# A change to a kernel

A Trainium2 kernel in Tile for eight cores. Each change is traced through the code before it is run; then its result is given, and at the end why.

## The inputs

From the reference program:

~~~python
kernel_name = 'mk_recurrent_d1_jaxref_r4_e8a0e9'
~~~

The reference program's inputs, by name, type and shape, before any split over the cores:

~~~text
L0_attn_x: bfloat16 [16, 512, 256]
L0_attn_w_in: bfloat16 [768, 256]
L0_attn_b_in: bfloat16 [768]
L0_attn_w_out: bfloat16 [256, 256]
L0_attn_b_out: bfloat16 [256]
L0_ffn_gate_w: bfloat16 [8, 256]
L0_ffn_w_gate: bfloat16 [8, 128, 256]
L0_ffn_w_up: bfloat16 [8, 128, 256]
L0_ffn_w_down: bfloat16 [8, 256, 128]
~~~

## The kernel

This version passes the check below. Parts that the changes do not touch are left out, as marked.

~~~python
from concourse import mybir, masks, bass
from concourse.libnrt import get_dma_mask_from_physical, logical_to_physical_core_id, PhysicalAddress
CORE = ("core_a", "core_b", "hbm")
BF = mybir.dt.bfloat16
F32 = mybir.dt.float32
ALU = mybir.AluOpType
ACT = mybir.ActivationFunctionType
AX = mybir.AxisListType
SYNC = mybir.DependencyInfo(mybir.DependencyClass.Sync, mybir.DependencyReason.DATA)
FULL = 128 * 128
NT = 15
def input_shard_spec():
    return {"L0_attn_x": (CORE, None, None), "L0_ffn_w_gate": (CORE, None, None),
            "L0_ffn_w_up": (CORE, None, None), "L0_ffn_w_down": (CORE, None, None)}
def kernel(tc, ins, outs):
    nc = tc.nc
    x, out = ins["L0_attn_x"], outs[0]
    xv = x.rearrange("b (t p) d -> p (b t) d", p=128)
    ov = out.rearrange("(r b) (t p) d -> p r (b t) d", p=128, b=2)
    from contextlib import ExitStack
    with ExitStack() as es:
        const = es.enter_context(tc.sbuf_pool(name="const", bufs=1))
        work = es.enter_context(tc.sbuf_pool(name="work", bufs=2))
        ppool = es.enter_context(tc.sbuf_pool(name="pp", bufs=4))
        psA = es.enter_context(tc.psum_pool(name="psA", bufs=2))
        psB = es.enter_context(tc.psum_pool(name="psB", bufs=2))
        psM = es.enter_context(tc.psum_pool(name="psM", bufs=2))
        xs = const.tile([128, 8, 256], BF, name="xs")
        win_n = const.tile([128, 6, 256], BF, name="win_n")
        wiv = ins["L0_attn_w_in"].rearrange("(e p) d -> p e d", p=128)
        gw_n = const.tile([8, 256], BF, name="gw_n")
        we_n = const.tile([128, 6, 128], BF, name="we_n")
        wout_n = const.tile([128, 2, 256], BF, name="wout_n")
        bq_n = const.tile([128, 2], BF, name="bq_n")
        bv_n = const.tile([128, 2], BF, name="bv_n")
        bo_n = const.tile([1, 256], BF, name="bo_n")
# ... lines 37 to 49 left out
        ident = const.tile([128, 128], BF, name="ident")
        masks.make_identity(nc, ident[:])
        shift = const.tile([128, 1], F32, name="shift")
        nc.vector.memset(shift[:], -64.0)
        ones = const.tile([128, 128], BF, name="ones")
        nc.vector.memset(ones[:], 1.0)
        mV = const.tile([128, 4], F32, name="mV")
        it = const.tile([128, 8], F32, name="it")
        nc.gpsimd.iota(it[:], [[1, 8]], base=-8, channel_multiplier=0, allow_small_or_imprecise_dtypes=True)
        pidx = const.tile([128, 1], mybir.dt.int32, name="pidx")
        nc.gpsimd.iota(pidx[:], [[0, 1]], base=0, channel_multiplier=1)
        hidx = const.tile([128, 1], mybir.dt.int32, name="hidx")
        nc.vector.tensor_scalar(hidx[:], pidx[:], 4, 3, ALU.logical_shift_right, ALU.bitwise_and)
        hf = const.tile([128, 1], F32, name="hf")
# ... lines 64 to 66 left out
        keep = const.tile([128, 2, 128], BF, name="keep")
        nc.gpsimd.affine_select(keep[:, 0, :], ones[:], pattern=[[1, 128]], compare_op=ALU.is_ge, fill=0.0, base=0, channel_multiplier=-1)
        nc.gpsimd.affine_select(keep[:, 1, :], ones[:], pattern=[[-1, 128]], compare_op=ALU.is_ge, fill=0.0, base=0, channel_multiplier=1)
        utri = const.tile([128, 128], BF, name="utri")
        nc.gpsimd.affine_select(utri[:], ones[:], pattern=[[1, 128]], compare_op=ALU.is_gt, fill=0.0, base=0, channel_multiplier=-1)
        k128 = const.tile([128, 8], F32, name="k128")
        nc.gpsimd.iota(k128[:], [[128, 8]], base=0, channel_multiplier=0, allow_small_or_imprecise_dtypes=True)
        jidx = const.tile([128, NT], F32, name="jidx")
        nc.gpsimd.iota(jidx[:], [[1, NT]], base=0, channel_multiplier=0, allow_small_or_imprecise_dtypes=True)
        ltri = const.tile([128, 8, 8], F32, name="ltri")
        nc.gpsimd.memset(ltri[:], 1.0)
        nc.gpsimd.affine_select(ltri[:], ltri[:], pattern=[[1, 8], [-1, 8]], compare_op=ALU.is_gt, fill=0.0, base=0, channel_multiplier=0)
        xd = nc.dram_tensor("xd", [NT * 128, 256], BF)
        yd = nc.dram_tensor("yd", [NT * 128, 256], BF)
        zt = const.tile([128, 256], BF, name="zt")
        nc.gpsimd.memset(zt[:], 0.0)
        zero_xd = nc.gpsimd.dma_start(out=xd.rearrange("(j p) d -> p j d", p=128), in_=zt[:].unsqueeze(1).to_broadcast([128, NT, 256]))
        front = [0]
        def wtile(shape, dt):
            front[0] += 1
            if front[0] % 2 and "moe" not in stored:
                return psM.tile(shape, dt, tag="w", name="wm")
            return psB.tile(shape, dt, tag="w", name="wb")
        stored = {}
        deferred = []
        def defer(f):
            if slots[0]:
                deferred.append(f)
            else:
                f()
        slots = [False]
        def evac(dst, src):
            nc.vector.tensor_copy(dst, src)
        stats = const.tile([128, 8, 6], F32, name="stats")
        mv = const.tile([128, 8, 2], F32, name="mv")
        rstd = const.tile([128, 8], F32, name="rstd")
        ve = const.tile([128, 8], F32, name="ve")
        mh = const.tile([128, 8], F32, name="mh")
        nc.vector.memset(mh[:], -0.5)
        xn = const.tile([128, 8, 256], BF, name="xn")
        xT = const.tile([128, 2, 8, 128], BF, name="xT")
        xnT = const.tile([128, 2, 8, 128], BF, name="xnT")
        def tposes(dst, src, p, copy):
            ps = wtile([128, 2, 2, 128], BF)
            for j in range(2):
                for dk in range(2):
                    nc.tensor.transpose(ps[:, dk, j, :], src[:, 2 * p + j, dk * 128:(dk + 1) * 128], ident[:])
            if copy is evac:
                evac(dst[:, :, 2 * p:2 * p + 2, :], ps[:])
            else:
                defer(lambda: copy(dst[:, :, 2 * p:2 * p + 2, :], ps[:]))
        def stats_of(p):
            ts = slice(2 * p, 2 * p + 2)
            for t in range(2 * p, 2 * p + 2):
                nc.vector.bn_stats(stats[:, t, :], xs[:, t, :])
            for t in range(2 * p, 2 * p + 2):
                nc.vector.bn_aggr(mv[:, t, :], stats[:, t, :])
            nc.vector.tensor_scalar(ve[:, ts], mv[:, ts, 1], 1e-5, None, ALU.add)
            nc.gpsimd.tensor_tensor(rstd[:, ts], ve[:, ts], mh[:, ts], ALU.pow)
        normed = set()
        def normalise(p):
            if p in normed:
                return
            normed.add(p)
            for t in range(2 * p, 2 * p + 2):
                nc.vector.tensor_scalar(xn[:, t, :], xs[:, t, :], mv[:, t, 0:1], rstd[:, t:t + 1], ALU.subtract, ALU.mult)
        def norm(p):
            normalise(p)
            tposes(xnT, xn, p, nc.scalar.copy if p < 2 else evac)
        def norm_w(t):
            if t in (4, 6):
                normalise(t // 2)
            xweight(t)
        winT = const.tile([128, 2, 6, 128], BF, name="winT")
        woT = const.tile([128, 2, 2, 128], BF, name="woT")
        bq = const.tile([128, 2], F32, name="bq")
        qT = const.tile([128, 2, 1024], BF, name="qT")
        kX = const.tile([128, 4, 2, 1024], BF, name="kX")
        v1 = const.tile([128, 8, 16, 17], BF, name="v1")
        nc.gpsimd.memset(v1[:, :, :, 16:17], 1.0)
        co = const.tile([128, 256], BF, name="co")
        def win_qk():
            ps = wtile([128, 2, 4, 128], BF)
            for e in (0, 2, 1, 3):
                for dk in range(2):
                    nc.tensor.transpose(ps[:, dk, e, :], win_n[:, e, dk * 128:(dk + 1) * 128], ident[:])
            nc.scalar.copy(winT[:, :, 0:4, :], ps[:])
        def win_vo():
            ps = wtile([128, 2, 4, 128], BF)
            for e in range(2):
                for dk in range(2):
                    nc.tensor.transpose(ps[:, dk, e, :], win_n[:, 4 + e, dk * 128:(dk + 1) * 128], ident[:])
                    nc.tensor.transpose(ps[:, dk, 2 + e, :], wout_n[:, e, dk * 128:(dk + 1) * 128], ident[:])
            defer(lambda: (nc.scalar.copy(winT[:, :, 4:6, :], ps[:, :, 0:2, :]), nc.scalar.copy(woT[:], ps[:, :, 2:4, :])))
        kfull = const.tile([128, 2, 1024], BF, name="kfull")
        def kproj(p, et):
            sl = slice(256 * p, 256 * p + 256)
            ps = wtile([128, 256], F32)
            for dk in range(2):
                nc.tensor.matmul(ps[:], winT[:, dk, 2 + et, :], xnT[:, dk, 2 * p:2 * p + 2, :], start=dk == 0, stop=dk == 1)
            def out(copy):
                copy(kfull[:, et, sl], ps[:])
                for v in range(4):
                    nc.vector.tensor_scalar(kX[:, v, et, sl], kfull[:, et, sl], mV[:, v:v + 1], None, ALU.mult)
            if p < 2:
                defer(lambda: out(nc.scalar.copy))
            else:
                out(nc.vector.tensor_copy)
        def qproj(p, et):
            sl = slice(256 * p, 256 * p + 256)
            pq = wtile([128, 256], F32)
            for dk in range(2):
                nc.tensor.matmul(pq[:], winT[:, dk, et, :], xnT[:, dk, 2 * p:2 * p + 2, :], start=dk == 0, stop=dk == 1)
            if p < 2:
                defer(lambda: nc.scalar.activation(qT[:, et, sl], pq[:], ACT.Identity, bias=bq[:, et:et + 1]))
            else:
                nc.vector.tensor_scalar(qT[:, et, sl], pq[:], bq[:, et:et + 1], None, ALU.add)
        def qk(p, et):
            kproj(p, et)
            qproj(p, et)
        def vproj(p):
            t = 2 * p
            ps = wtile([128, 2, 256], F32)
            for j in range(2):
                for dk in range(2):
                    nc.tensor.matmul(ps[:, j, :], xnT[:, dk, t + j, :], winT[:, dk, 4:6, :], start=dk == 0, stop=dk == 1)
            src = ps[:].rearrange("p j (h c) -> p j h c", c=16)
            if p < 2:
                defer(lambda: nc.scalar.copy(v1[:, t:t + 2, :, 0:16], src))
            else:
                evac(v1[:, t:t + 2, :, 0:16], src)
        nc.gpsimd.memset(co[:], 0.0)
        def co_row():
            ps = wtile([1, 256], F32)
            for dk in range(2):
                nc.tensor.matmul(ps[:], bv_n[:, dk:dk + 1], woT[:, dk, :, :], start=dk == 0, stop=False)
            nc.tensor.matmul(ps[:], ones[0:1, 0:1], bo_n[:], start=False, stop=True)
            nc.vector.tensor_copy(co[0:1, :], ps[:])
        xw = const.tile([128, 8, 256], BF, name="xw")
        rw = const.tile([128, 8], F32, name="rw")
        slot = const.tile([128, 8], mybir.dt.uint32, name="slot")
        eid = const.tile([128, NT], mybir.dt.int32, name="eid")
        R8 = [128, 8, 8]
        gwT = const.tile([128, 2, 8], BF, name="gwT")
        def gw_t():
            psg = wtile([128, 2, 8], BF)
            for dk in range(2):
                nc.tensor.transpose(psg[:, dk, :], gw_n[:, dk * 128:(dk + 1) * 128], ident[0:8, 0:8])
            evac(gwT[:], psg[:])
        def routing():
# ... lines 217 to 222 left out
            G = const.tile([128, 8], F32, name="G")
            nc.vector.tensor_copy(G[:], lg[:, 8, :])
            yield 0
            L = const.tile(R8, F32, name="L")
            nc.vector.tensor_tensor(L[:], G[:].unsqueeze(1).to_broadcast(R8), mv[:, :, 0:1].to_broadcast(R8), ALU.mult)
            nc.vector.tensor_tensor(L[:], lg[:, 0:8, :], L[:], ALU.subtract)
            top = const.tile([128, 8], F32, name="top")
            nc.vector.tensor_reduce(top[:], L[:], AX.X, ALU.max)
            eq = const.tile(R8, F32, name="eq")
            nc.vector.tensor_tensor(eq[:], L[:], top[:].unsqueeze(2).to_broadcast(R8), ALU.is_equal)
            nc.vector.tensor_tensor(eq[:], eq[:], it[:].unsqueeze(1).to_broadcast(R8), ALU.mult)
            first = const.tile([128, 8], F32, name="first")
            nc.vector.tensor_reduce(first[:], eq[:], AX.X, ALU.min)
            oh = const.tile(R8, BF, name="oh")
# ... lines 237 to 246 left out
            z = const.tile([128, 8], F32, name="z")
# ... lines 248 to 251 left out
            tot = const.tile([128, 8], F32, name="tot")
            nc.vector.tensor_copy(tot[:], rk[:, 8, :])
            tmp = const.tile(R8, F32, name="tmp")
            nc.vector.tensor_tensor(tmp[:], tot[:].unsqueeze(2).to_broadcast(R8), k128[:].unsqueeze(1).to_broadcast(R8), ALU.is_gt)
            ce = const.tile([128, 8], F32, name="ce")
            nc.vector.tensor_reduce(ce[:], tmp[:], AX.X, ALU.add)
            nc.vector.tensor_tensor(tmp[:], ltri[:], ce[:].unsqueeze(1).to_broadcast(R8), ALU.mult)
            be = const.tile([128, 8], F32, name="be")
            nc.vector.tensor_reduce(be[:], tmp[:], AX.X, ALU.add)
            b128 = const.tile([128, 8], F32, name="b128")
            nc.vector.tensor_scalar(b128[:], be[:], 128.0, None, ALU.mult)
            tmp2 = const.tile(R8, F32, name="tmp2")
            nc.vector.tensor_tensor(tmp2[:], rk[:, 0:8, :], b128[:].unsqueeze(1).to_broadcast(R8), ALU.add)
            nc.vector.tensor_tensor(tmp2[:], tmp2[:], oh[:], ALU.mult)
            sf = const.tile([128, 8], F32, name="sf")
# ... lines 267 to 270 left out
            tmp3 = const.tile(R15, F32, name="tmp3")
            nc.vector.tensor_tensor(tmp3[:], jidx[:].unsqueeze(2).to_broadcast(R15), be[:].unsqueeze(1).to_broadcast(R15), ALU.is_ge)
            ef = const.tile([128, NT], F32, name="ef")
# ... lines 274 to 276 left out
        def xweight(t):
            nc.vector.tensor_scalar(xw[:, t, :], xn[:, t, :], rw[:, t:t + 1], None, ALU.mult)
        def scatter(t):
            i = nc.gpsimd.indirect_dma_start(out=xd[:, :], out_offset=bass.IndirectOffsetOnAxis(ap=slot[:, t:t + 1], axis=0), in_=xw[:, t, :], in_offset=None)
            for p in scat:
                tc.declare_no_dep(i.ins, p.ins.name, reason="slots are unique")
            scat.append(i)
        wmine = const.tile([128, 768], BF, name="wmine")
        wall = const.tile([128, 8, 768], BF, name="wall")
        def wexp():
            ps = wtile([128, 6, 128], BF)
            for i in range(6):
                nc.tensor.transpose(ps[:, i, :], we_n[:, i, :], ident[:])
            def share():
                nc.scalar.copy(wmine[:].rearrange("p (i c) -> p i c", c=128), ps[:])
                with tc.collective(replica_groups=[list(range(8))], shared_outs=[wall[:]], sems=1) as cc:
                    cc.remote_dma_broadcast_einops(wall[:], wmine[:], remote_sem=cc.sems[0], repeat="R p f -> S p R f")
                    cc.wait_inc(cc.sems[0], 16, acquire=[wall[:]])
            defer(share)
        xsrt = const.tile([128, NT, 256], BF, name="xsrt")
        ysil = const.tile([128, NT, 256], BF, name="ysil")
        gt = const.tile([128, 8, 256], BF, name="gt")
        groups = [(0, 4), (4, 8), (8, 12), (12, 15)]
        regs = {}
        def moe_load():
            for g0, g1 in groups:
                ld = nc.sync.dma_start(out=xsrt[:, g0:g1, :], in_=xd[g0 * 128:g1 * 128, :].rearrange("(j p) d -> p j d", p=128))
                for p in scat:
                    tc.add_manual_dep(ld.ins, p.ins.name, SYNC, reason="sorted rows")
            _, vals = nc.values_load_multi_w_load_instructions(eid[0:1, 0:NT], engines=[mybir.EngineType.PE], min_val=0, max_val=7,
                                                               skip_runtime_bounds_check_because="clamped to 0..7 above")
            for j in range(NT):
                regs[j] = vals[j]
        pairs = [(j, min(j + 2, NT)) for j in range(0, NT, 2)]
        live = {}
        def moe_t(p):
            g0, g1 = pairs[p]
            n = g1 - g0
            ps = psB.tile([128, 2, 2, 128], BF, tag="w", name="wt")
            for j in range(n):
                for dk in range(2):
                    nc.tensor.transpose(ps[:, dk, j, :], xsrt[:, g0 + j, dk * 128:(dk + 1) * 128], ident[:])
            xsT = live[p, "x"] = work.tile([128, 2, 2, 128], BF, tag="xsT", name="xsT")
            evac(xsT[:, :, 0:n, :], ps[:, :, 0:n, :])
        def moe_gu(p):
            g0, g1 = pairs[p]
            gu = live[p, "gu"] = psM.tile([128, 2, 2, 128], F32, tag="w", name="gu")
            xsT = live.pop((p, "x"))
            for j in range(g1 - g0):
                for i in range(2):
                    for dk in range(2):
                        o = 256 * i + 128 * dk
                        nc.tensor.matmul(gu[:, i, j, :], wall[:, bass.ds(regs[g0 + j], 1), o:o + 128], xsT[:, dk, j, :], start=dk == 0, stop=dk == 1)
        def moe_h(p):
            g0, g1 = pairs[p]
            n = g1 - g0
            gu = live.pop((p, "gu"))
            th = work.tile([128, 2, 128], F32, tag="th")
            nc.scalar.activation(th[:, 0:n, :], gu[:, 0, 0:n, :], ACT.Tanh, scale=0.5)
            hh = live[p, "h"] = work.tile([128, 2, 128], BF, tag="hh", bufs=3, name="hh")
            nc.vector.scalar_tensor_tensor(th[:, 0:n, :], th[:, 0:n, :], 1.0, gu[:, 0, 0:n, :], ALU.add, ALU.mult)
            nc.vector.tensor_tensor(hh[:, 0:n, :], th[:, 0:n, :], gu[:, 1, 0:n, :], ALU.mult)
        def moe_y(p):
            g0, g1 = pairs[p]
            hh = live.pop((p, "h"))
            yp = live[p, "y"] = psM.tile([128, 2, 256], F32, tag="w", name="yp")
            for j in range(g1 - g0):
                nc.tensor.matmul(yp[:, j, :], hh[:, j, :], wall[:, bass.ds(regs[g0 + j], 1), 512:768], start=True, stop=True)
        def moe_s(p):
            g0, g1 = pairs[p]
            n = g1 - g0
            yp = live.pop((p, "y"))
            ty = work.tile([128, 2, 256], F32, tag="ty")
            nc.scalar.activation(ty[:, 0:n, :], yp[:, 0:n, :], ACT.Tanh, scale=0.25)
            nc.vector.scalar_tensor_tensor(ysil[:, g0:g1, :], ty[:, 0:n, :], 1.0, yp[:, 0:n, :], ALU.add, ALU.mult)
            if p % 2:
                g0 -= 2
                nc.sync.dma_start(out=yd[g0 * 128:g1 * 128, :].rearrange("(j p) d -> p j d", p=128), in_=ysil[:, g0:g1, :])
        def moe_pipe():
            n = len(pairs)
            for k in range(2 * n + 4):
                for f, at in ((moe_s, 5), (moe_h, 2), (moe_y, 4), (moe_gu, 1), (moe_t, 0)):
                    if k >= at and (k - at) % 2 == 0 and (k - at) // 2 < n:
                        f((k - at) // 2)
                yield
        def gather(t):
            nc.gpsimd.indirect_dma_start(out=gt[:, t, :], out_offset=None, in_=yd[:, :], in_offset=bass.IndirectOffsetOnAxis(ap=slot[:, t:t + 1], axis=0))
        NCH = 8
        mine = [const.tile([128, 1, 256], BF, name=f"mine{i}") for i in range(NCH)]
        recv = [const.tile([128, 8, 1, 256], BF, name=f"recv{i}") for i in range(NCH)]
        P = {}
        ops = [(b, kt, et, v) for b in range(2) for kt in range(4) for et in range(2) for v in range(4)]
        PS = {}
        def span(kt):
            return max(kt - 1, 0), min(kt + 2, 4)
        def score(i):
            b, kt, et, v = ops[i]
            g0, g1 = span(kt)
            n = (g1 - g0) * 128
            ps = PS[i] = psA.tile([128, 2, 512], F32, tag="s", name="s")
            for j in range(2):
                r = 64 * j
                nc.tensor.matmul(ps[:, j, 0:n], kX[r:r + 64, v, et, b * 512 + kt * 128:b * 512 + kt * 128 + 128],
                                 qT[r:r + 64, et, b * 512 + g0 * 128:b * 512 + g1 * 128], start=True, stop=True)
        def expo(i, on_dve):
            b, kt, et, v = ops[i]
            g0, g1 = span(kt)
            n = (g1 - g0) * 128
            if (b, kt) not in P:
                P[(b, kt)] = ppool.tile([128, 16, 384], BF, tag="P", name="P")
            Pt = P[(b, kt)]
            h0 = et * 8 + v
            off = (g0 - (kt - 1)) * 128
            nc.scalar.activation(Pt[:, h0:h0 + 5:4, off:off + n], PS.pop(i)[:, :, 0:n], ACT.Exp, bias=shift[:, 0:1], scale=0.25)
            if v == 3:
                hs = slice(et * 8, et * 8 + 8)
                for side in range(2):
                    if kt == 3 * side:
                        continue
                    blk = Pt[:, hs, 256 * side:256 * side + 128]
                    if on_dve and (side == 1 or kt == 3):
                        nc.vector.tensor_tensor(blk, blk, keep[:, side:side + 1, :].to_broadcast([128, 8, 128]), ALU.mult)
                    else:
                        sg = 2 * side - 1
                        nc.gpsimd.affine_select(blk, blk, pattern=[[0, 8], [-sg, 128]], compare_op=ALU.is_ge, fill=0.0, base=0, channel_multiplier=sg)
        sbuf_s = const.tile([128, 8, 256], F32, name="sbuf_s")
        ctxs = {}
        rds = const.tile([128, 8, 16], F32, name="rds")
        flags = const.tile([128, 8], F32, name="flags")
        def check_rows(cc):
            cl = work.tile([128, 8, 16], F32, tag="sg", name="cl")
            nc.vector.tensor_scalar(cl[:], rds[:], 1e-33, 1e31, ALU.max, ALU.min)
            nc.vector.tensor_tensor(cl[:], cl[:], rds[:], ALU.is_equal)
            cb = const.tile([128, 1], BF, name="cb")
            with nc.allow_low_precision(reason="counts up to 128"):
                nc.vector.tensor_reduce(cb[:], cl[:], AX.XY, ALU.add)
            pf = psB.tile([128, 1], F32, tag="w", name="pf")
            nc.tensor.matmul(pf[:], ones[:], cb[:], start=True, stop=True)
            fm = const.tile([128, 1], F32, name="fm")
            nc.vector.tensor_copy(fm[:], pf[:])
            cc.remote_dma_broadcast_einops(flags[:], fm[:], remote_sem=cc.sems[NCH], repeat="R p f -> S p (R f)")
            cc.wait_inc(cc.sems[NCH], 16, acquire=[flags[:]])
        def fallback():
            fb = ppool.tile([128, 16, 384], BF, tag="P", name="fb")
            mk = fb[:, 0, :]
            nc.vector.memset(mk, 0.0)
            for side in range(2):
                sg = 1 - 2 * side
                nc.gpsimd.affine_select(fb[:, 0, 256 * side:256 * side + 128], fb[:, 0, 256 * side:256 * side + 128], pattern=[[sg, 128]],
                                        compare_op=ALU.is_ge, fill=-1e30, base=0, channel_multiplier=-sg)
            for t in range(8):
                b, qt = t // 4, t % 4
                g0, g1 = span(qt)
                n = (g1 - g0) * 128
                off = (g0 - (qt - 1)) * 128
                cp = psM.tile([128, 16, 17], F32, tag="w", name="fcp")
                for g in range(8):
                    et, v = g // 4, g % 4
                    ps = psA.tile([128, 2, 512], F32, tag="s", name="fs")
                    for j in range(2):
                        r = 64 * j
                        nc.tensor.matmul(ps[:, j, 0:n], qT[r:r + 64, et, t * 128:t * 128 + 128],
                                         kX[r:r + 64, v, et, b * 512 + g0 * 128:b * 512 + g1 * 128], start=True, stop=False)
                    for j in range(2):
                        nc.tensor.matmul(ps[:, j, 0:n], ident[:], mk[:, off:off + n], start=False, stop=True)
                    mx = work.tile([128, 2], F32, tag="rd", name="mx")
                    nc.vector.tensor_reduce(mx[:], ps[:, :, 0:n], AX.X, ALU.max)
                    nc.vector.tensor_scalar(mx[:], mx[:], -0.25, None, ALU.mult)
                    pq = fb[:, 2 + 4 * (g % 2):4 + 4 * (g % 2), 0:n]
                    for j in range(2):
                        nc.scalar.activation(pq[:, j, :], ps[:, j, 0:n], ACT.Exp, bias=mx[:, j:j + 1], scale=0.25)
                    pt = psB.tile([128, 2, 3, 128], BF, tag="w", name="fpt")
                    pk = fb[:, 10 + 2 * (g % 2):12 + 2 * (g % 2), 0:n]
                    for j in range(2):
                        for k in range(g1 - g0):
                            nc.tensor.transpose(pt[:, j, k, :], pq[:, j, k * 128:(k + 1) * 128], ident[:])
                    nc.vector.tensor_copy(pk, pt[:, :, 0:g1 - g0, :].rearrange("p j k c -> p j (k c)"))
                    for j in range(2):
                        h = et * 8 + v + 4 * j
                        for k in range(g0, g1):
                            nc.tensor.matmul(cp[:, h, :], pk[:, j, (k - g0) * 128:(k - g0 + 1) * 128], v1[:, b * 4 + k, h, :], start=k == g0, stop=k == g1 - 1)
                weigh(t, cp)
                for _ in finish_b(t, True):
                    pass
            with tc.collective(replica_groups=[list(range(8))], shared_outs=[r[:] for r in recv], sems=NCH) as cc:
                for t in range(8):
                    send(cc, t)
        def weigh(t, cp):
            rd = rds[:, t, :]
            nc.vector.reciprocal(rd, cp[:, :, 16])
            ctx = ctxs[t] = work.tile([128, 16, 16], BF, tag="ctx", name="ctx")
            nc.vector.tensor_tensor(ctx[:], cp[:, :, 0:16], rd.unsqueeze(2).to_broadcast([128, 16, 16]), ALU.mult)
        def finish_a(t):
            b, qt = t // 4, t % 4
            cp = wtile([128, 16, 17], F32)
            kts = [k for k in (qt - 1, qt, qt + 1) if 0 <= k < 4]
            for h in range(16):
                for k in kts:
                    o = (qt - (k - 1)) * 128
                    nc.tensor.matmul(cp[:, h, :], P[(b, k)][:, h, o:o + 128], v1[:, b * 4 + k, h, :], start=k == kts[0], stop=k == kts[-1])
                if h == 7:
                    yield 0
            weigh(t, cp)
            yield 1
        def finish_b(t, last=False):
            cf = ctxs[t][:].rearrange("p a b -> p (a b)")
            ps = wtile([128, 2, 128], BF)
            for dk in range(2):
                nc.tensor.transpose(ps[:, dk, :], cf[:, dk * 128:(dk + 1) * 128], ident[:])
            cT = work.tile([128, 2, 128], BF, tag="cT")
            nc.vector.tensor_copy(cT[:], ps[:])
            yield 1
            po = wtile([128, 256], F32)
            nc.tensor.matmul(po[:], ident[:], xn[:, t, :], start=True, stop=False)
            nc.tensor.matmul(po[:], ones[:], co[:], start=False, stop=False)
            for dk in range(2):
                nc.tensor.matmul(po[:], cT[:, dk, :], woT[:, dk, :, :], start=False, stop=dk == 1)
            if t < SPLIT and not last:
                nc.vector.tensor_copy(sbuf_s[:, t, :], po[:])
                stored[t] = 1
            else:
                combine(t, po[:])
            yield
        done = {}
        def send(cc, i):
            for arm in tc.SwitchCoreId([mybir.EngineType.Pool, mybir.EngineType.SP]):
                rank = arm.logical % 8
                base = arm.logical - rank
                phys = [logical_to_physical_core_id(base + r, arm.node_id_4, trn_type="TRN2") for r in range(8)]
                if rank == 0:
                    cc.wait_entry_barrier(synchronizes=[recv[i][:]])
                    inc = sum(bin(get_dma_mask_from_physical(phys[r], phys[0])).count("1") for r in range(1, 8))
                    cc.wait_inc(cc.sems[i], inc, acquire=[recv[i][:]])
                    nc.sync.dma_start(out=ov[:, 0, i, :], in_=mine[i][:, 0, :])
                    nc.sync.dma_start(out=ov[:, 1:8, i, :], in_=recv[i][:, 1:8, 0, :])
                else:
                    pa = PhysicalAddress.from_phys(phys[0], node_id=arm.node_id_4)
                    cc.remote_dma(recv[i][:, rank, :, :], mine[i][:], remote_sem=cc.sems[i], pid=pa.pnc,
                                  routing_id=pa.rid, dma_engine_mask=get_dma_mask_from_physical(phys[rank], phys[0]))
        def combine(t, src):
            sg = work.tile([128, 256], F32, tag="sg")
            nc.vector.scalar_tensor_tensor(sg[:], src, 0.25, gt[:, t, :], ALU.mult, ALU.mult)
            nc.vector.tensor_tensor(mine[t][:, 0, :], sg[:], xs[:, t, :], ALU.add)
            done[t] = now[0]
        SPLIT = 6
        now = [0]
        def one(cost, f, *a):
            f(*a)
            yield cost
        def both(t):
            yield from finish_a(t)
            yield from finish_b(t)
        E = mybir.EngineType
        with ExitStack() as ms:
            ms.enter_context(tc.manual_schedule(engines={E.Activation}))
            r = routing()
            stats_of(0)
            nc.gpsimd.tensor_copy(bq[:], bq_n[:])
            win_qk()
            stats_of(1)
            gw_t()
            for p in range(3):
                tposes(xT, xs, p, nc.scalar.copy)
            norm(0)
            stats_of(2)
            stats_of(3)
            tposes(xT, xs, 3, nc.scalar.copy)
            qk(0, 0)
            next(r)
            score(0)
            score(1)
            def route():
                yield 1
                yield from r
            state = dict(routed=None, loaded=None, moe=None)
            gathered, sent = {}, []
            def route_then_note():
                yield from route()
                state["routed"] = now[0]
            def moe_all():
                stored["moe"] = 1
                yield from moe_pipe()
                state["moe"] = now[0]
            def piece(f, *a):
                f(*a)
                yield 0
            def pieces(*fs):
                for f in fs:
                    f[0](*f[1:])
                    yield 0
            bg = [(0, route_then_note()), (0, pieces((kproj, 0, 1), (qproj, 0, 1), (norm, 1), (kproj, 1, 0), (qproj, 1, 0), (wexp,), (kproj, 1, 1), (qproj, 1, 1), (win_vo,), (vproj, 0), (vproj, 1), (co_row,), (norm, 2), (norm, 3), (kproj, 2, 0), (qproj, 2, 0), (qproj, 3, 0)))]
            bg += [(18, both(0)), (0, pieces((kproj, 2, 1), (qproj, 2, 1), (qproj, 3, 1), (kproj, 3, 0), (kproj, 3, 1))),
                   (26, both(1)), (0, pieces((vproj, 2), (vproj, 3))), (34, both(2)), (34, both(3)), (50, both(4)), (58, both(5)), (61, both(6)), (62, both(7))]
            moe_q = [(0, moe_all())]
            class Chains:
                def __init__(self, queue, width):
                    self.queue, self.width, self.active = queue, width, []
                def step(self, i):
                    while True:
                        while len(self.active) < self.width and self.queue and self.queue[0][0] <= i:
                            self.active.append([i, self.queue.pop(0)[1]])
                        for c in self.active:
                            if c[0] <= i:
                                break
                        else:
                            return False
                        self.active.remove(c)
                        self.active.append(c)
                        try:
                            c[0] = i + 1 + (next(c[1]) or 0)
                            return True
                        except StopIteration:
                            self.active.remove(c)
                def left(self):
                    return bool(self.queue or self.active)
            bgs, moes = Chains(bg, 2), Chains(moe_q, 1)
            cc = None
            slots[0] = True
            for i in range(64):
                now[0] = i
                expo(i, (state["moe"] is not None and i < state["moe"] + 14) or i >= 56)
                for f in deferred:
                    f()
# ... lines 600 to 602 left out
                if state["routed"] is not None and i > state["routed"] and len(scat) < 8:
                    norm_w(len(scat))
                    scatter(len(scat))
                    if len(scat) == 8:
                        moe_load()
                        state["loaded"] = i
                elif state["moe"] is not None and i > state["moe"] and len(gathered) < 8:
                    t = len(gathered)
                    gather(t)
                    gathered[t] = i
                if state["loaded"] is not None and i >= state["loaded"] + 8:
                    moes.step(i)
                bgs.step(i)
                if i < 8:
                    bgs.step(i)
                for t in range(SPLIT):
                    if t in stored and t not in done and t in gathered and i >= gathered[t] + 5:
                        combine(t, sbuf_s[:, t, :])
                        break
                if cc is None and state["loaded"] is not None:
                    cc = ms.enter_context(tc.collective(replica_groups=[list(range(8))], shared_outs=[r[:] for r in recv] + [flags[:]], sems=NCH + 1))
                for t in range(8):
                    if t in done and t not in sent and i >= done[t] + 4:
                        send(cc, t)
                        sent.append(t)
                        break
            i = 64
            while moes.left():
                moes.step(i)
                i += 1
            for t in range(len(gathered), 8):
                gather(t)
            while bgs.left():
                bgs.step(i)
                i += 1
            for t in range(SPLIT):
                if t not in done:
                    combine(t, sbuf_s[:, t, :])
            for t in range(8):
                if t not in sent:
                    send(cc, t)
            check_rows(cc)
        low = const.tile([1, 1], F32, name="low")
        nc.vector.tensor_reduce(low[:], flags[0:1, :], AX.X, ALU.min)
        good = const.tile([1, 1], mybir.dt.int32, name="good")
# ... lines 648 to 652 left out
~~~

## The check

Each version is built for the chip and then run in the instruction-level simulator with its race detector on. The run must end, and the outputs must be finite and agree with the reference within bounds. A version can fail by a data race, a semaphore race, a deadlock, NaN or inf, wrong values, a read of memory that it has not written, or a refusal by the build. The simulator fills memory that was never written with NaN and refuses most reads of bytes that still belong to an earlier tile. Tile gives a tile its slot at its first write; tiles of one tag take their slots in the order in which the code first writes them, while other ready work may be reordered; a deadlock over slots is found when the kernel is built.

## Change 1, to the kernel above

~~~diff
--- before.py
+++ after.py
@@ -21,10 +21,10 @@
     with ExitStack() as es:
         const = es.enter_context(tc.sbuf_pool(name="const", bufs=1))
         work = es.enter_context(tc.sbuf_pool(name="work", bufs=2))
-        ppool = es.enter_context(tc.sbuf_pool(name="pp", bufs=4))
+        ppool = es.enter_context(tc.sbuf_pool(name="pp", bufs=10))
         psA = es.enter_context(tc.psum_pool(name="psA", bufs=2))
-        psB = es.enter_context(tc.psum_pool(name="psB", bufs=2))
-        psM = es.enter_context(tc.psum_pool(name="psM", bufs=2))
+        psB = es.enter_context(tc.psum_pool(name="psB", bufs=3))
+        psC = es.enter_context(tc.psum_pool(name="psC", bufs=1))
         xs = const.tile([128, 8, 256], BF, name="xs")
         win_n = const.tile([128, 6, 256], BF, name="win_n")
         wiv = ins["L0_attn_w_in"].rearrange("(e p) d -> p e d", p=128)
@@ -81,11 +81,7 @@
         zt = const.tile([128, 256], BF, name="zt")
         nc.gpsimd.memset(zt[:], 0.0)
         zero_xd = nc.gpsimd.dma_start(out=xd.rearrange("(j p) d -> p j d", p=128), in_=zt[:].unsqueeze(1).to_broadcast([128, NT, 256]))
-        front = [0]
         def wtile(shape, dt):
-            front[0] += 1
-            if front[0] % 2 and "moe" not in stored:
-                return psM.tile(shape, dt, tag="w", name="wm")
             return psB.tile(shape, dt, tag="w", name="wb")
         stored = {}
         deferred = []
@@ -142,8 +138,8 @@
         bq = const.tile([128, 2], F32, name="bq")
         qT = const.tile([128, 2, 1024], BF, name="qT")
         kX = const.tile([128, 4, 2, 1024], BF, name="kX")
-        v1 = const.tile([128, 8, 16, 17], BF, name="v1")
-        nc.gpsimd.memset(v1[:, :, :, 16:17], 1.0)
+        v1 = const.tile([128, 8, 16, 32], BF, name="v1")
+        nc.gpsimd.memset(v1[:, :, :, 16:32], 1.0)
         co = const.tile([128, 256], BF, name="co")
         def win_qk():
             ps = wtile([128, 2, 4, 128], BF)
@@ -191,10 +187,14 @@
                 for dk in range(2):
                     nc.tensor.matmul(ps[:, j, :], xnT[:, dk, t + j, :], winT[:, dk, 4:6, :], start=dk == 0, stop=dk == 1)
             src = ps[:].rearrange("p j (h c) -> p j h c", c=16)
+            def out(copy):
+                copy(v1[:, t:t + 2, :, 0:16], src)
+                vset.update((t, t + 1))
             if p < 2:
-                defer(lambda: nc.scalar.copy(v1[:, t:t + 2, :, 0:16], src))
+                defer(lambda: out(nc.scalar.copy))
             else:
-                evac(v1[:, t:t + 2, :, 0:16], src)
+                out(evac)
+        vset = set()
         nc.gpsimd.memset(co[:], 0.0)
         def co_row():
             ps = wtile([1, 256], F32)
@@ -320,7 +320,7 @@
             evac(xsT[:, :, 0:n, :], ps[:, :, 0:n, :])
         def moe_gu(p):
             g0, g1 = pairs[p]
-            gu = live[p, "gu"] = psM.tile([128, 2, 2, 128], F32, tag="w", name="gu")
+            gu = live[p, "gu"] = psB.tile([128, 2, 2, 128], F32, tag="w", name="gu")
             xsT = live.pop((p, "x"))
             for j in range(g1 - g0):
                 for i in range(2):
@@ -339,7 +339,7 @@
         def moe_y(p):
             g0, g1 = pairs[p]
             hh = live.pop((p, "h"))
-            yp = live[p, "y"] = psM.tile([128, 2, 256], F32, tag="w", name="yp")
+            yp = live[p, "y"] = psB.tile([128, 2, 256], F32, tag="w", name="yp")
             for j in range(g1 - g0):
                 nc.tensor.matmul(yp[:, j, :], hh[:, j, :], wall[:, bass.ds(regs[g0 + j], 1), 512:768], start=True, stop=True)
         def moe_s(p):
@@ -362,15 +362,21 @@
         def gather(t):
             nc.gpsimd.indirect_dma_start(out=gt[:, t, :], out_offset=None, in_=yd[:, :], in_offset=bass.IndirectOffsetOnAxis(ap=slot[:, t:t + 1], axis=0))
         NCH = 8
+        SPLIT = 4
         mine = [const.tile([128, 1, 256], BF, name=f"mine{i}") for i in range(NCH)]
         recv = [const.tile([128, 8, 1, 256], BF, name=f"recv{i}") for i in range(NCH)]
         P = {}
-        ops = [(b, kt, et, v) for b in range(2) for kt in range(4) for et in range(2) for v in range(4)]
+        def phase(ph):
+            return [(ph, kt, vi) for kt in range(4) for vi in range(2)]
+        ops = [o for ph in range(8) for o in phase(ph)]
+        ops = phase(0)[0:2] + phase(1)[0:2] + phase(0)[2:] + phase(1)[2:] + ops[16:]
+        at = {o: i for i, o in enumerate(ops)}
         PS = {}
         def span(kt):
             return max(kt - 1, 0), min(kt + 2, 4)
         def score(i):
-            b, kt, et, v = ops[i]
+            ph, kt, vi = ops[i]
+            b, et, v = ph // 4, ph // 2 % 2, ph % 2 * 2 + vi
             g0, g1 = span(kt)
             n = (g1 - g0) * 128
             ps = PS[i] = psA.tile([128, 2, 512], F32, tag="s", name="s")
@@ -379,28 +385,28 @@
                 nc.tensor.matmul(ps[:, j, 0:n], kX[r:r + 64, v, et, b * 512 + kt * 128:b * 512 + kt * 128 + 128],
                                  qT[r:r + 64, et, b * 512 + g0 * 128:b * 512 + g1 * 128], start=True, stop=True)
         def expo(i, on_dve):
-            b, kt, et, v = ops[i]
+            ph, kt, vi = ops[i]
             g0, g1 = span(kt)
             n = (g1 - g0) * 128
-            if (b, kt) not in P:
-                P[(b, kt)] = ppool.tile([128, 16, 384], BF, tag="P", name="P")
-            Pt = P[(b, kt)]
-            h0 = et * 8 + v
+            if (ph, kt) not in P:
+                P[(ph, kt)] = ppool.tile([128, 4, 384], BF, tag="P", name="P")
+            Pt = P[(ph, kt)]
             off = (g0 - (kt - 1)) * 128
-            nc.scalar.activation(Pt[:, h0:h0 + 5:4, off:off + n], PS.pop(i)[:, :, 0:n], ACT.Exp, bias=shift[:, 0:1], scale=0.25)
-            if v == 3:
-                hs = slice(et * 8, et * 8 + 8)
+            nc.scalar.activation(Pt[:, 2 * vi:2 * vi + 2, off:off + n], PS.pop(i)[:, :, 0:n], ACT.Exp, bias=shift[:, 0:1], scale=0.25)
+            if vi == 1:
                 for side in range(2):
                     if kt == 3 * side:
                         continue
-                    blk = Pt[:, hs, 256 * side:256 * side + 128]
-                    if on_dve and (side == 1 or kt == 3):
-                        nc.vector.tensor_tensor(blk, blk, keep[:, side:side + 1, :].to_broadcast([128, 8, 128]), ALU.mult)
+                    blk = Pt[:, :, 256 * side:256 * side + 128]
+                    if on_dve:
+                        nc.vector.tensor_tensor(blk, blk, keep[:, side:side + 1, :].to_broadcast([128, 4, 128]), ALU.mult)
                     else:
                         sg = 2 * side - 1
-                        nc.gpsimd.affine_select(blk, blk, pattern=[[0, 8], [-sg, 128]], compare_op=ALU.is_ge, fill=0.0, base=0, channel_multiplier=sg)
-        sbuf_s = const.tile([128, 8, 256], F32, name="sbuf_s")
-        ctxs = {}
+                        nc.gpsimd.affine_select(blk, blk, pattern=[[0, 4], [-sg, 128]], compare_op=ALU.is_ge, fill=0.0, base=0, channel_multiplier=sg)
+        def head(ph, j):
+            return ph // 2 % 2 * 8 + ph % 2 * 2 + j // 2 + 4 * (j % 2)
+        sbuf_s = const.tile([128, SPLIT, 256], F32, name="sbuf_s")
+        ctx = const.tile([128, 8, 16, 16], BF, name="ctx")
         rds = const.tile([128, 8, 16], F32, name="rds")
         flags = const.tile([128, 8], F32, name="flags")
         def check_rows(cc):
@@ -417,19 +423,18 @@
             cc.remote_dma_broadcast_einops(flags[:], fm[:], remote_sem=cc.sems[NCH], repeat="R p f -> S p (R f)")
             cc.wait_inc(cc.sems[NCH], 16, acquire=[flags[:]])
         def fallback():
-            fb = ppool.tile([128, 16, 384], BF, tag="P", name="fb")
-            mk = fb[:, 0, :]
-            nc.vector.memset(mk, 0.0)
+            mk = const.tile([128, 384], BF, name="mk")
+            nc.vector.memset(mk[:], 0.0)
             for side in range(2):
                 sg = 1 - 2 * side
-                nc.gpsimd.affine_select(fb[:, 0, 256 * side:256 * side + 128], fb[:, 0, 256 * side:256 * side + 128], pattern=[[sg, 128]],
-                                        compare_op=ALU.is_ge, fill=-1e30, base=0, channel_multiplier=-sg)
+                blk = mk[:, 256 * side:256 * side + 128]
+                nc.gpsimd.affine_select(blk, blk, pattern=[[sg, 128]], compare_op=ALU.is_ge, fill=-1e30, base=0, channel_multiplier=-sg)
             for t in range(8):
                 b, qt = t // 4, t % 4
                 g0, g1 = span(qt)
                 n = (g1 - g0) * 128
                 off = (g0 - (qt - 1)) * 128
-                cp = psM.tile([128, 16, 17], F32, tag="w", name="fcp")
+                cp = psB.tile([128, 16, 17], F32, tag="w", name="fcp")
                 for g in range(8):
                     et, v = g // 4, g % 4
                     ps = psA.tile([128, 2, 512], F32, tag="s", name="fs")
@@ -439,14 +444,15 @@
                                          kX[r:r + 64, v, et, b * 512 + g0 * 128:b * 512 + g1 * 128], start=True, stop=False)
                     for j in range(2):
                         nc.tensor.matmul(ps[:, j, 0:n], ident[:], mk[:, off:off + n], start=False, stop=True)
+                    fb = ppool.tile([128, 4, 384], BF, tag="P", name="fb")
                     mx = work.tile([128, 2], F32, tag="rd", name="mx")
                     nc.vector.tensor_reduce(mx[:], ps[:, :, 0:n], AX.X, ALU.max)
                     nc.vector.tensor_scalar(mx[:], mx[:], -0.25, None, ALU.mult)
-                    pq = fb[:, 2 + 4 * (g % 2):4 + 4 * (g % 2), 0:n]
+                    pq = fb[:, 0:2, 0:n]
                     for j in range(2):
                         nc.scalar.activation(pq[:, j, :], ps[:, j, 0:n], ACT.Exp, bias=mx[:, j:j + 1], scale=0.25)
                     pt = psB.tile([128, 2, 3, 128], BF, tag="w", name="fpt")
-                    pk = fb[:, 10 + 2 * (g % 2):12 + 2 * (g % 2), 0:n]
+                    pk = fb[:, 2:4, 0:n]
                     for j in range(2):
                         for k in range(g1 - g0):
                             nc.tensor.transpose(pt[:, j, k, :], pq[:, j, k * 128:(k + 1) * 128], ident[:])
@@ -454,7 +460,7 @@
                     for j in range(2):
                         h = et * 8 + v + 4 * j
                         for k in range(g0, g1):
-                            nc.tensor.matmul(cp[:, h, :], pk[:, j, (k - g0) * 128:(k - g0 + 1) * 128], v1[:, b * 4 + k, h, :], start=k == g0, stop=k == g1 - 1)
+                            nc.tensor.matmul(cp[:, h, :], pk[:, j, (k - g0) * 128:(k - g0 + 1) * 128], v1[:, b * 4 + k, h, 0:17], start=k == g0, stop=k == g1 - 1)
                 weigh(t, cp)
                 for _ in finish_b(t, True):
                     pass
@@ -462,24 +468,51 @@
                 for t in range(8):
                     send(cc, t)
         def weigh(t, cp):
-            rd = rds[:, t, :]
-            nc.vector.reciprocal(rd, cp[:, :, 16])
-            ctx = ctxs[t] = work.tile([128, 16, 16], BF, tag="ctx", name="ctx")
-            nc.vector.tensor_tensor(ctx[:], cp[:, :, 0:16], rd.unsqueeze(2).to_broadcast([128, 16, 16]), ALU.mult)
-        def finish_a(t):
-            b, qt = t // 4, t % 4
-            cp = wtile([128, 16, 17], F32)
-            kts = [k for k in (qt - 1, qt, qt + 1) if 0 <= k < 4]
-            for h in range(16):
-                for k in kts:
-                    o = (qt - (k - 1)) * 128
-                    nc.tensor.matmul(cp[:, h, :], P[(b, k)][:, h, o:o + 128], v1[:, b * 4 + k, h, :], start=k == kts[0], stop=k == kts[-1])
-                if h == 7:
+            rd = work.tile([128, 16], F32, tag="fr", name="fr")
+            nc.vector.reciprocal(rd[:], cp[:, :, 16])
+            nc.vector.tensor_tensor(ctx[:, t, :, :], cp[:, :, 0:16], rd[:].unsqueeze(2).to_broadcast([128, 16, 16]), ALU.mult)
+        acc = {}
+        def pv(ph, kt):
+            b = ph // 4
+            g0, g1 = span(kt)
+            off = (g0 - (kt - 1)) * 128
+            if kt == 0:
+                acc[ph] = psC.tile([128, 512], F32, tag="acc", name="acc")
+            for j in range(4):
+                nc.tensor.matmul(acc[ph][32 * j:32 * j + 32, g0 * 128:g1 * 128], v1[:, b * 4 + kt, head(ph, j), :],
+                                 P[(ph, kt)][:, j, off:off + (g1 - g0) * 128], start=kt == 0, stop=kt == 3, tile_position=(0, 32 * j), skip_group_check=True)
+        def phase_half(ph, f):
+            et, vp = ph // 2 % 2, ph % 2
+            t = ph // 4 * 4 + 2 * f
+            a = work.tile([128, 256], BF, tag="a", name="a")
+            nc.vector.tensor_copy(a[:], acc[ph][:, 256 * f:256 * f + 256])
+            yield 0
+            ps = wtile([128, 2, 4, 32], BF)
+            for k in range(2):
+                nc.tensor.transpose(ps[:, k, :, :], a[:, 128 * k:128 * k + 128], ident[:])
+            rd = rds[:, t:t + 2, 4 * (ph % 4):4 * (ph % 4) + 4]
+            nc.vector.reciprocal(rd, ps[:, :, :, 16])
+            for k in range(2):
+                dst = ctx[:, t + k, et * 8:et * 8 + 8, :].rearrange("p (half v) d -> p v half d", half=2)[:, 2 * vp:2 * vp + 2, :, :]
+                nc.vector.tensor_tensor(dst, ps[:, k, :, 0:16].rearrange("p (v half) d -> p v half d", half=2),
+                                        rds[:, t + k, 4 * (ph % 4):4 * (ph % 4) + 4].rearrange("p (v half) -> p v half", half=2).unsqueeze(3).to_broadcast([128, 2, 2, 16]), ALU.mult)
+        def phase_chain(ph):
+            for kt in range(4):
+                ready = at[(ph, kt, 1)] + 2
+                if ready > now[0]:
+                    yield ready - now[0] - 1
+                while ph // 4 * 4 + kt not in vset:
                     yield 0
-            weigh(t, cp)
-            yield 1
+                pv(ph, kt)
+                yield 0
+                if kt >= 2:
+                    yield from phase_half(ph, kt - 2)
+                    if ph % 4 == 3:
+                        for t in range(ph // 4 * 4 + 2 * kt - 4, ph // 4 * 4 + 2 * kt - 2):
+                            yield 0
+                            yield from finish_b(t)
         def finish_b(t, last=False):
-            cf = ctxs[t][:].rearrange("p a b -> p (a b)")
+            cf = ctx[:, t, :, :].rearrange("p a b -> p (a b)")
             ps = wtile([128, 2, 128], BF)
             for dk in range(2):
                 nc.tensor.transpose(ps[:, dk, :], cf[:, dk * 128:(dk + 1) * 128], ident[:])
@@ -518,14 +551,7 @@
             nc.vector.scalar_tensor_tensor(sg[:], src, 0.25, gt[:, t, :], ALU.mult, ALU.mult)
             nc.vector.tensor_tensor(mine[t][:, 0, :], sg[:], xs[:, t, :], ALU.add)
             done[t] = now[0]
-        SPLIT = 6
         now = [0]
-        def one(cost, f, *a):
-            f(*a)
-            yield cost
-        def both(t):
-            yield from finish_a(t)
-            yield from finish_b(t)
         E = mybir.EngineType
         with ExitStack() as ms:
             ms.enter_context(tc.manual_schedule(engines={E.Activation}))
@@ -545,6 +571,7 @@
             next(r)
             score(0)
             score(1)
+            norm(1)
             def route():
                 yield 1
                 yield from r
@@ -564,9 +591,8 @@
                 for f in fs:
                     f[0](*f[1:])
                     yield 0
-            bg = [(0, route_then_note()), (0, pieces((kproj, 0, 1), (qproj, 0, 1), (norm, 1), (kproj, 1, 0), (qproj, 1, 0), (wexp,), (kproj, 1, 1), (qproj, 1, 1), (win_vo,), (vproj, 0), (vproj, 1), (co_row,), (norm, 2), (norm, 3), (kproj, 2, 0), (qproj, 2, 0), (qproj, 3, 0)))]
-            bg += [(18, both(0)), (0, pieces((kproj, 2, 1), (qproj, 2, 1), (qproj, 3, 1), (kproj, 3, 0), (kproj, 3, 1))),
-                   (26, both(1)), (0, pieces((vproj, 2), (vproj, 3))), (34, both(2)), (34, both(3)), (50, both(4)), (58, both(5)), (61, both(6)), (62, both(7))]
+            bg = [(0, route_then_note()), (0, pieces((qproj, 1, 0), (kproj, 1, 0), (win_vo,), (vproj, 0), (vproj, 1), (kproj, 0, 1), (qproj, 0, 1), (kproj, 1, 1), (qproj, 1, 1), (wexp,), (co_row,), (norm, 2), (norm, 3), (kproj, 2, 0), (qproj, 2, 0), (qproj, 3, 0), (kproj, 3, 0), (vproj, 2), (vproj, 3), (kproj, 2, 1), (qproj, 2, 1), (qproj, 3, 1), (kproj, 3, 1)))]
+            ph_q = [(0, phase_chain(ph)) for ph in range(8)]
             moe_q = [(0, moe_all())]
             class Chains:
                 def __init__(self, queue, width):
@@ -589,7 +615,7 @@
                             self.active.remove(c)
                 def left(self):
                     return bool(self.queue or self.active)
-            bgs, moes = Chains(bg, 2), Chains(moe_q, 1)
+            bgs, moes, phs = Chains(bg, 2), Chains(moe_q, 1), Chains(ph_q, 1)
             cc = None
             slots[0] = True
             for i in range(64):
@@ -612,9 +638,12 @@
                     gathered[t] = i
                 if state["loaded"] is not None and i >= state["loaded"] + 8:
                     moes.step(i)
+                phs.step(i)
                 bgs.step(i)
-                if i < 8:
+                for _ in range(2 if i < 2 else 1 if i < 8 else 0):
                     bgs.step(i)
+                if i >= 8:
+                    phs.step(i)
                 for t in range(SPLIT):
                     if t in stored and t not in done and t in gathered and i >= gathered[t] + 5:
                         combine(t, sbuf_s[:, t, :])
@@ -632,8 +661,9 @@
                 i += 1
             for t in range(len(gathered), 8):
                 gather(t)
-            while bgs.left():
-                bgs.step(i)
+            while phs.left():
+                now[0] = i
+                phs.step(i)
                 i += 1
             for t in range(SPLIT):
                 if t not in done:
~~~

### Trace

**1. The diff, in order.**
- `ppool` 4→10 bufs. `psM` goes, `psB` becomes 3, new `psC` has 1.
- `wtile` always draws from `psB`, tag "w".
- `v1` widens from 17 to 32 columns, with 16:32 set to one.
- `vproj` records tiles in `vset`.
- `gu`, `yp` and `fcp` move to `psB`.
- `SPLIT` 6→4. `ops` becomes (phase, kt, vi), 64 entries, with phases 0 and 1 interleaved.
- `expo` writes P tiles `[128, 4, 384]`; masks cover 4 heads.
- `sbuf_s` is halved; `ctx` becomes one const tile.
- `fallback` gets `mk` and an `fb` per group.
- `pv`, `phase_half`, `phase_chain` replace `finish_a`.
- `norm(1)` moves before the loop, `bg` is reordered, `phs` is added, and the tail drains `phs` instead of `bgs`.

**2. Space.** `psA` is `[128, 2, 512]` F32, 4 KiB, two banks, times 2 = 4 banks. `psB` 3, `psC` 1: 8 banks, exactly PSUM. In SBUF, P falls from 4×12288 = 49152 to 10×3072 = 30720 bytes; `v1` grows 3840, `ctx` is 4096, `sbuf_s` loses 4096, `mk` and `a` are small. The total shrinks.

**3. Accumulation in `acc`.** Does `start=kt == 0` on part of the bank lose sums? kt=0 has span (0,2): columns 0:256, start. kt=1: 0:384 without start. kt=2: 128:512. kt=3: 256:512. The Trainium skill's PSUM page says `first_mm` clears bits across the bank in the written quadrants, and that a later matmul adds where the bit is set and overwrites where it is clear. So at kt=1 columns 0:256 add and 256:384 overwrite; at kt=2 column block 3 is overwritten first. Each j has its own quadrant, `32 * j:32 * j + 32`, so four starts in one bank do not clear one another.

**4. Tile position.** The stationary operand is `v1[:, ..., head(ph, j), :]`, 128×32, from partition 0; the output starts at 32j. `tile_position=(0, 32 * j)` agrees with both. The TensorE page requires exactly that match, and different column tiles may share a bank. N is at most 384.

**5. Early read of `acc`.** `phase_half(ph, 0)` runs after kt=2 and reads columns 0:256. Query block 0 needs kt 0,1; block 1 needs kt 0,1,2. Both are complete. `stop` is not yet set, but the `pv` matmuls carry `skip_group_check=True`, the PSUM page says that the hardware allows a synchronised read in mid-group, and Tile orders VectorE against TensorE on the bank. The second half reads 256:512 after kt=3. The next phase's `acc` comes after both copies in code, so one `psC` slot suffices.

**6. Head order.** Originally h = et*8 + v + 4*j. Now slot j = 2*vi + half and v = 2*(ph%2) + vi; `head` gives et*8 + 2*(ph%2) + j//2 + 4*(j%2), equal. In `ctx` the view `(half v)` puts head at 4*half+v, sliced by `2 * vp:2 * vp + 2`; the source view `(v half)` agrees. The transpose puts `a` partition 32j+c in column 32j+c, so index 16 is the denominator. `rds[:, t:t + 2, 4*(ph%4)...]` is `[128, 2, 4]`, like `ps[:, :, :, 16]`; all 16 columns of every t are filled before `check_rows`. Rounding sums to BF keeps the exponent range and adds only relative error of bf16 size.

**7. P bytes.** kt=0: off 128, writes 128:384, left mask skipped. kt=3: off 0, writes 0:256, right mask skipped. `pv` reads the same ranges. `keep[:, 0]` is c−p≥0, matching sg=−1, so dropping the old `side == 1 or kt == 3` condition is numerically harmless.

**8. Are score operands written in time?** The lines after `for f in deferred` are left out; the two initial scores imply score(i+2). Pieces: i=0 `qproj(1,0)`, 1 `kproj(1,0)`, 2 `win_vo`, 3 and 4 `vproj`, 5 `kproj(0,1)`, 6 `qproj(0,1)`, 7 `kproj(1,1)`. Deferred evacuations are emitted one iteration later. Op 4 (phase 0, kt=1) needs q block 2: `qproj(1,0)` is emitted at i=1, score at 2. Op 6 needs `kproj(1,0)`, emitted at 2, score at 4. Op 16 (et 1) is scored at 14, with its pieces from 5 to 7. From i=8 one piece runs per i: `qproj(1,1)` at 8, `kproj(2,0)` 13, `kproj(3,0)` 16; op 32 is scored at 30. `kproj(3,1)` falls at 22, ahead of phase 6 (op 48). The chain ends inside the loop, so the removed `bgs` drain leaves nothing behind.

**9. Extra steps.** Would doubled `phs.step(i)` speed things up? `c[0] = i + 1 + ...` blocks a chain from a second step in one i. So it is about one step each. Phase 0: pv at 3, 7, 9, half at 10–11 with pv kt=3 at 11, end 13. Phase 1 ends 19, phase 2 27. Phase 3: 27, 29, 31, `finish_b(0)` 34, `finish_b(3)` 48–50, then pv(4,0) at 51.

**10. P slots.** Can `expo` on the in-order Activation queue block for ever? Op 20 makes the 11th tile; pv(0,0) was at 3. Tightest: op 52 is tile 26 (from 0) and needs tile 16, (4,0), whose `pv` is at 51. Op 54 needs (4,1), at 52; op 58 (4,3), at 55; op 62 (5,1), at 58. Each `pv` precedes the `expo` that needs its slot, and its `v1` evacuation is earlier in the code. No cycle.

**11. Three `psB` slots.** `moe_gu` at step 2p+1 is freed by `moe_h` at 2p+2; `yp` at 2p+4 is freed at 2p+5; so one lives across steps. The routing tile `lg` lives from before the loop to i=2, beside one deferred piece. `phase_half` and `finish_b` read each tile in the step that makes it. Three suffice; tiles in routing's left-out lines cannot be counted.

**12. `gt` before `combine`.** With SPLIT 4, `finish_b(4)` belongs to phase 7. Phase 5 runs 57–63, so phase 7 lies past the loop, after `for t in range(len(gathered), 8): gather(t)`. For t<4 the copy in `sbuf_s` waits on `t in gathered`. `co`, `woT` and `xn` are written before i=34, the first `finish_b`.

**13. Fallback.** `fcp` holds one `psB` slot and `fpt` rotates in the others. `fb` uses 0:2 and 2:4, disjoint; `v1[..., 0:17]` matches `cp`.

**14. Weighing.** No step leads to a failure. The riskiest access is the partial-bank accumulation into `acc` with its read before stop; `start=kt == 0` per quadrant and the spans keep its sums right. Residual risks are slot pressure from unseen routing tiles and the builder's view of the column tiles. The forecast is a pass.

Verdict before the run: it passes the check (chance of passing: 80 in 100).

### Result

The version passed the check.

## Why change 1 passed

A near version read memory that it had not written, or went out of bounds:

~~~text
concourse.bass_interp.WorkerFailure: Worker process crashed during simulation: 1 (exit code 1), 2 (exit code 1), 3 (exit code 1), 4 (exit code 1), 5 (exit code 1), 6 (exit code 1), 7 (exit code 1), 8 (exit code 1)
Worker 1 raised RuntimeError: Attempt to read data for sbuf tensor v1_184 (id: 41) accessed memory that's partially uninitialized
(The other workers' errors are in this exception's `raised`, and on stderr.)
~~~

From that version to this one:

~~~diff
--- before.py
+++ after.py
@@ -188,8 +188,12 @@
                     nc.tensor.matmul(ps[:, j, :], xnT[:, dk, t + j, :], winT[:, dk, 4:6, :], start=dk == 0, stop=dk == 1)
             src = ps[:].rearrange("p j (h c) -> p j h c", c=16)
+            def out(copy):
+                copy(v1[:, t:t + 2, :, 0:16], src)
+                vset.update((t, t + 1))
             if p < 2:
-                defer(lambda: nc.scalar.copy(v1[:, t:t + 2, :, 0:16], src))
+                defer(lambda: out(nc.scalar.copy))
             else:
-                evac(v1[:, t:t + 2, :, 0:16], src)
+                out(evac)
+        vset = set()
         nc.gpsimd.memset(co[:], 0.0)
         def co_row():
@@ -498,4 +502,6 @@
                 if ready > now[0]:
                     yield ready - now[0] - 1
+                while ph // 4 * 4 + kt not in vset:
+                    yield 0
                 pv(ph, kt)
                 yield 0
@@ -566,4 +572,5 @@
             score(0)
             score(1)
+            norm(1)
             def route():
                 yield 1
@@ -585,8 +592,6 @@
                     f[0](*f[1:])
                     yield 0
-            bg = [(0, route_then_note()), (0, pieces((norm, 1), (kproj, 1, 0), (qproj, 1, 0), (win_vo,), (vproj, 0), (vproj, 1), (kproj, 0, 1), (qproj, 0, 1), (kproj, 1, 1), (qproj, 1, 1), (wexp,), (co_row,), (norm, 2), (norm, 3), (kproj, 2, 0), (qproj, 2, 0), (qproj, 3, 0)))]
-            rest = [(0, pieces((kproj, 2, 1), (qproj, 2, 1), (qproj, 3, 1), (kproj, 3, 0), (kproj, 3, 1), (vproj, 2), (vproj, 3)))]
+            bg = [(0, route_then_note()), (0, pieces((qproj, 1, 0), (kproj, 1, 0), (win_vo,), (vproj, 0), (vproj, 1), (kproj, 0, 1), (qproj, 0, 1), (kproj, 1, 1), (qproj, 1, 1), (wexp,), (co_row,), (norm, 2), (norm, 3), (kproj, 2, 0), (qproj, 2, 0), (qproj, 3, 0), (kproj, 3, 0), (vproj, 2), (vproj, 3), (kproj, 2, 1), (qproj, 2, 1), (qproj, 3, 1), (kproj, 3, 1)))]
             ph_q = [(0, phase_chain(ph)) for ph in range(8)]
-            bg += rest
             moe_q = [(0, moe_all())]
             class Chains:
@@ -636,7 +641,7 @@
                 phs.step(i)
                 bgs.step(i)
-                if i < 8:
+                for _ in range(2 if i < 2 else 1 if i < 8 else 0):
                     bgs.step(i)
-                else:
+                if i >= 8:
                     phs.step(i)
                 for t in range(SPLIT):
~~~

The likeliest place to break was the first read of `v1`. Columns 16:32 come from `memset`, columns 0:16 only from the copy in `vproj`, and for p < 2 that copy is deferred.

`pv(0, 0)` is ready at `at[(0, 0, 1)] + 2` = 3. `vproj(0)` is the fourth piece, run at i=3 after `phs.step(i)`, so its copy is emitted with the deferred list at i=4. Without a guard, `pv` would stand before the copy in the code. Tile orders accesses as the code writes them, so the matmul would not wait for a later write.

`while ph // 4 * 4 + kt not in vset:` holds the chain. `vset.update((t, t + 1))` runs when the copy is emitted, not when `vproj` is called, so `pv(0, 0)` moves to i=4, behind the copy.

The near version had no such loop. Its list put `vproj(0)` fifth, with the copy due at i=5, while `pv(0, 0)` was ready at 3. "partially uninitialized" on `v1` fits: the ones were there, the values were not. The message names the tensor, not the instruction, so `pv(0, 0)` is the likely reader. The new `bg` order brings the copy to i=4, still too late for 3; the `vset` loop is the rule that decides, and it comes from the code.

On a chip. No chip run of this version is shown, and a pass in the simulator leaves that open.

The trace in hindsight. No step weighed the guard that decided it: step 1 lists `vset` and no later step returns to it.

Step 9 is false: "Phase 0: pv at 3, 7, 9". `pv(0, 0)` is held by the `vset` loop and comes at 4; 7 and 9 recount correctly. Step 10 repeats it: "pv(0,0) was at 3"; it was 4, still well before op 20.

The other slot times recount: (4,0) at 51, (4,1) at 52, (4,3) at 55, (5,1) at 58.

Steps 8 and 11 rest on left-out lines for the score call and routing. The pass settles, for the simulator and builder, the doubts of step 14 about slots and column tiles.

To carry over. When a change makes a consumer chain follow its own ready times, check that every producer's deferred write is emitted in the code before the consumer's read, and that any guard is set at that emission, not at the producer's call.
